# A change to a kernel

A Trainium2 kernel in raw Bass. Each change is traced through the code before it is run; then its result is given, and at the end why.

## The inputs

The reference program's inputs, by name, type and shape:

~~~text
x: float32 [100000, 128]
src: int32 [50000]
dst: int32 [50000]
edge_attr_16: float32 [50000, 16]
node_type_3: int32 [100000]
L0_gnn_Wv: float32 [128, 128]
L0_gnn_asv: float32 [128]
L0_gnn_adv: float32 [128]
L0_gnn_Wev: float32 [16, 128]
L0_gnn_aev: float32 [128]
L0_gnn_bv: float32 [128]
L0_gnn_Wr: float32 [128, 128]
L0_gnn_asr: float32 [128]
L0_gnn_adr: float32 [128]
L0_gnn_Wer: float32 [16, 128]
L0_gnn_aer: float32 [128]
L0_gnn_br: float32 [128]
L0_gnn_Wi: float32 [128, 128]
L0_gnn_asi: float32 [128]
L0_gnn_adi: float32 [128]
L0_gnn_Wei: float32 [16, 128]
L0_gnn_aei: float32 [128]
L0_gnn_bi: float32 [128]
~~~

## The kernel

This version passes the check below. Parts that the changes do not touch are left out, as marked.

~~~python
import concourse.bass as bass
from concourse import mybir
from contextlib import ExitStack
def gat_kernel(nc, x, src, dst, edge_attr, node_type, convs, out):
    fp32 = mybir.dt.float32
    i32 = mybir.dt.int32
    bf16 = mybir.dt.bfloat16
    ALU = mybir.AluOpType
    ACT = mybir.ActivationFunctionType
    X_AXIS = mybir.AxisListType.X
    N, C = x.shape
    E, ED = edge_attr.shape
    P = 128
    T = 3
    BIG = 1.0e30
    EPS = 1e-5
    TINY = 1e-16
    BJ = 8
    BLOCK = P * BJ
    FULL_BLOCKS = N // BLOCK
    TAIL_P = (N - FULL_BLOCKS * BLOCK) // BJ
    BLOCKS = FULL_BLOCKS + 1
    assert FULL_BLOCKS * BLOCK + TAIL_P * BJ == N
    SLOTS = 4
    BLOCK_LOOPS = FULL_BLOCKS // SLOTS
    U = 7
    LANE_EDGES = -(-E // (P * U * SLOTS)) * U * SLOTS
    GROUPS = LANE_EDGES // U
    FULL_LANES = E // LANE_EDGES
    LAST_LANE = E - FULL_LANES * LANE_EDGES
    assert FULL_LANES == P - 1 and 1 < LAST_LANE < LANE_EDGES
# ... lines 32 to 36 left out
    LATER = GROUPS - RING - DIRECT
# ... lines 38 to 40 left out
    ATTR_CHUNK = LANE_EDGES // 4
# ... lines 42 to 44 left out
    acc_rows = nc.dram_tensor("acc_rows", (P * LANE_EDGES, C), fp32).ap()
# ... lines 46 to 50 left out
    with ExitStack() as ctx:
# ... lines 52 to 55 left out
        def sem(name):
            return ctx.enter_context(nc.semaphore(name))
# ... lines 58 to 60 left out
        W3 = sb("W3", [P, T, C])
        WT = sb("WT", [P, T, C])
        We3 = sb("We3", [ED, T, C])
        WeT = sb("WeT", [P, T, ED])
        a_src = sb("a_src", [P, T])
        a_dst = sb("a_dst", [P, T])
        a_edge = sb("a_edge", [P, T])
        a_edge_bc = sb("a_edge_bc", [P, T, P])
        V_src = sb("V_src", [P, T])
        V_dst = sb("V_dst", [P, T])
        g_edge = sb("g_edge", [P, T, ED])
        bias_parts = sb("bias_parts", [T * REP, BJ * C], bf16)
        src_idx = sb("src_idx", [P, LANE_EDGES], i32)
        row_idx = sb("row_idx", [P, LANE_EDGES], i32)
        out_idx = sb("out_idx", [P, LANE_EDGES], i32)
        fix_idx = sb("fix_idx", [P, 1], i32)
        restart = sb("restart", [P, LANE_EDGES])
        head_end = sb("head_end", [P, LANE_EDGES])
        edge_score = sb("edge_score", [P, LANE_EDGES, T])
        M_all = sb("M_all", [P, LANE_EDGES + 1])
        S_all = sb("S_all", [P, LANE_EDGES + 1])
# ... lines 82 to 93 left out
        px = sb("px", [P, U, C])
# ... lines 95 to 101 left out
        rs = sb("rs", [P, BJ])
# ... lines 103 to 111 left out
        cols = sb("cols", [P, 6])
        cin = sb("cin", [P, 4])
        types = px[:, :, :].rearrange("p a c -> p (a c)")[:, 0:BLOCKS * BJ].bitcast(i32)\
            .rearrange("p (b j) -> p b j", j=BJ)
        dI = acc[:, 0, 0:4, :].rearrange("p a c -> p (a c)")[:, 0:LANE_EDGES].bitcast(i32)
        nI = acc[:, 1, 0:4, :].rearrange("p a c -> p (a c)")[:, 0:LANE_EDGES].bitcast(i32)
        pI = xst[:, 0, 0:4, :].rearrange("p a c -> p (a c)")[:, 0:LANE_EDGES].bitcast(i32)
        dF = xst[:, 1, 0:4, :].rearrange("p a c -> p (a c)")[:, 0:LANE_EDGES]
        nF = accT[:, 0, 0:LANE_EDGES]
        pF = accT[:, 1, 0:LANE_EDGES]
        hd = px[:, 0:4, :].rearrange("p a c -> p (a c)")[:, 0:LANE_EDGES]
        attr_c = acc[:, :, :, :].rearrange("p q u c -> p (q u c)")[:, 0:ATTR_CHUNK * ED]\
            .rearrange("p (j d) -> p j d", d=ED)
        attr_prod = accT[:, :, :].rearrange("p q n -> p (q n)")[:, 0:ATTR_CHUNK * ED]\
            .rearrange("p (j d) -> p j d", d=ED)
        ps_x = [pb("ps_x0"), pb("ps_x1")]
        ps_b = [pb("ps_b0"), pb("ps_b1")]
        ps_w = [pb("ps_w0"), pb("ps_w1")]
        banks = [*ps_w, *ps_b]
        ps_a = pb("ps_a")
        ps_o = pb("ps_o", 1024, bf16)
        s_const = sem("s_const")
        s_par = sem("s_par")
# ... lines 135 to 143 left out
        s_setT = sem("s_setT")
        s_setC = sem("s_setC")
# ... lines 146 to 172 left out
        e_rep = sem("e_rep")
        e_ohT_ps = sem("e_ohT_ps")
        e_ohT = sem("e_ohT")
        e_expo = sem("e_expo")
        e_exp = sem("e_exp")
        e_px = sem("e_px")
        e_acc = sem("e_acc")
        e_accT_ps = sem("e_accT_ps")
        e_accT = sem("e_accT")
        e_w = sem("e_w")
        e_w_used = sem("e_w_used")
        e_bsel = sem("e_bsel")
        e_bsel_used = sem("e_bsel_used")
        e_z = sem("e_z")
        e_var = sem("e_var")
        e_std = sem("e_std")
        e_norm_par = sem("e_norm_par")
        e_norm = sem("e_norm")
# ... lines 191 to 196 stand in the diff
        e_dve_a = sem("e_dve_a")
        e_dve_b = sem("e_dve_b")
        e_dve_c = sem("e_dve_c")
        e_dve_n = sem("e_dve_n")
        e_scan = sem("e_scan")
        s_dve_last = sem("s_dve_last")
        f_pe = sem("f_pe")
        f_dve = sem("f_dve")
        f_act = sem("f_act")
        f_rows = sem("f_rows")
        f_head = sem("f_head")
        f_out = sem("f_out")
        PAR_LOADS = 5 * T
        BIAS_LOADS = T
        block = ctx.enter_context(nc.Block())
        @block.sync
        def _(sp):
            def value(v):
# ... lines 215 to 231 left out
            flat = src[0:FULL_LANES * LANE_EDGES].rearrange("(p j) -> p j", j=LANE_EDGES)
            sp.dma_start(src_idx[0:112, :], flat[0:112, :]).then_inc(s_src, 16)
            sp.dma_start(src_idx[112:FULL_LANES, :], flat[112:FULL_LANES, :]).then_inc(s_src, 16)
            sp.dma_start(src_idx[FULL_LANES:P, 0:LAST_LANE],
                         src[FULL_LANES * LANE_EDGES:E].rearrange("(a j) -> a j", a=1)).then_inc(s_src, 16)
# ... lines 237 to 247 left out
            for t, (W, a_s, a_d, We, a_e, b) in enumerate(convs):
                sp.dma_start(W3[:, t, :], W).then_inc(s_par, 16)
                sp.dma_start(We3[:, t, :], We).then_inc(s_par, 16)
                for col, a in ((a_src, a_s), (a_dst, a_d), (a_edge, a_e)):
                    sp.dma_start(col[:, t:t + 1], a.rearrange("(c a) -> c a", a=1)).then_inc(s_par, 16)
            sp.wait_ge(s_pad, 7)
            first = FULL_LANES * LANE_EDGES
            for buf, shift in ((dI, 0), (nI, 1), (pI, -1)):
                body = dst[max(shift, 0):][0:FULL_LANES * LANE_EDGES].rearrange("(p j) -> p j", j=LANE_EDGES)
# ... lines 257 to 259 left out
                else:
                    sp.dma_start(buf[0:1, 1:LANE_EDGES],
                                 dst[0:LANE_EDGES - 1].rearrange("(a j) -> a j", a=1)).then_inc(s_dst, 16)
                    body = dst[LANE_EDGES - 1:first - 1].rearrange("(p j) -> p j", j=LANE_EDGES)
# ... lines 264 to 270 left out
            def node_step(b, i, k):
                known = isinstance(b, int)
                if (not known or b > 0) and (not known or b + 3 < BLOCKS):
                    load_block(b + 3, i + (1 if k > 0 else 0), (k + 3) % SLOTS, size(b + 3))
                if not known or b + 2 < BLOCKS:
                    store_rows(b + 2, (k + 2) % SLOTS, size(b + 2))
                if not known or b > 0:
                    store_out(b - 1, (k + 3) % SLOTS, size(b - 1))
            for b in range(2):
                store_rows(b, b, P)
            for b in range(SLOTS):
                node_step(b, 0, b)
            with sp.Fori(1, BLOCK_LOOPS - 1) as i:
                for k in range(SLOTS):
                    node_step(SLOTS * i + k, i, k)
            for b in range(SLOTS * (BLOCK_LOOPS - 1), BLOCKS + 1):
                node_step(b, b // SLOTS, b % SLOTS)
            kept = acc_rows.rearrange("(p j) c -> p j c", j=LANE_EDGES)
# ... lines 289 to 298 left out
            def announce(i, k):
                landed = value(16 * i)
                sp.wait_ge(s_refill[k], landed)
                sp.sem_inc(s_xs, 1)
# ... lines 303 to 306 left out
            with sp.Fori(2, LATER // SLOTS + 1) as i:
# ... lines 308 to 313 left out
            with sp.Fori(LATER // SLOTS + 1, GROUPS // SLOTS) as i:
                for k in range(SLOTS):
                    keep(SLOTS * i + k, k % 2)
            for q in range(2):
                sp.wait_ge(s_keep[q], 16 * (GROUPS // 2))
        @block.gpsimd
        def _(pool):
            pool.memset(src_idx[:, :], 0).then_inc(s_pad, 1)
            pool.memset(types[:, FULL_BLOCKS, :], 0).then_inc(s_pad, 1)
            pool.memset(ident[:, :], 0.0).then_inc(s_const, 1)
            pool.memset(own_j[:, :], 1.0).then_inc(s_const, 1)
            for v in (onehot3[:, :, :, :], bias_parts[:, :]):
                pool.memset(v, 0).then_inc(s_pad, 1)
            pool.wait_ge(s_const, 2)
            pool.affine_select(out=ident[:, :], in_=ident[:, :], compare_op=ALU.not_equal, fill=1.0,
                               base=0, pattern=[[-1, P]], channel_multiplier=1).then_inc(s_const, 1)
            pool.affine_select(out=own_j[:, :], in_=own_j[:, :], compare_op=ALU.is_ge, fill=0.0,
                               base=0, pattern=[[-T, BJ]], channel_multiplier=1).then_inc(s_const, 1)
            pool.wait_ge(s_const, 4)
            pool.affine_select(out=own_j[:, :], in_=own_j[:, :], compare_op=ALU.is_ge, fill=0.0,
                               base=T - 1, pattern=[[T, BJ]], channel_multiplier=-1).then_inc(s_const, 1)
            pool.memset(ones[:, :], 1.0).then_inc(s_const, 1)
            pool.iota(lane_base[:, :], [[0, 1]], base=-1, channel_multiplier=LANE_EDGES).then_inc(s_const, 1)
            for buf in (dI, nI, pI):
                pool.memset(buf, PAD_DST).then_inc(s_pad, 1)
            full = edge_attr[0:FULL_LANES * LANE_EDGES, :].rearrange("(p j) d -> p j d", j=LANE_EDGES)
            CHUNK_STEPS = T * (1 + ED.bit_length() - 1)
            def load_attr(c):
                lo, hi = c * ATTR_CHUNK, (c + 1) * ATTR_CHUNK
                if c == 0:
                    pool.wait_ge(s_idx, 1)
                    pool.wait_ge(s_setC, 2)
# ... lines 346 to 350 left out
                if n > 0:
                    e = FULL_LANES * LANE_EDGES + lo
                    pool.dma_start(attr_c[FULL_LANES:P, 0:n, :],
                                   edge_attr[e:e + n, :].rearrange("(a j) d -> a j d", a=1)).then_inc(s_attr, 16)
            def edge_scores(c):
# ... lines 356 to 359 left out
                for t in range(T):
                    pool.tensor_tensor(attr_prod, attr_c, g_edge[:, t, :].unsqueeze(1)
                                       .to_broadcast([P, ATTR_CHUNK, ED]), ALU.mult).then_inc(s_score, 1)
                    done += 1
                    pool.wait_ge(s_score, done)
                    half = ED // 2
                    while half:
                        into = attr_prod[:, :, 0:half] if half > 1 else edge_score[:, lo:hi, t:t + 1]
                        pool.tensor_tensor(into, attr_prod[:, :, 0:half], attr_prod[:, :, half:2 * half],
                                           ALU.add).then_inc(s_score, 1)
# ... lines 370 to 413 left out
            for g in range(RING):
# ... lines 415 to 417 left out
                if g >= 3:
                    src_landed(LATER + g - 3)
                    pool.sem_inc(s_xs, 1)
            for g in range(RING - 3, RING):
                src_landed(LATER + g)
                pool.sem_inc(s_xs, 1)
# ... lines 424 to 426 left out
            for g in range(GROUPS + LAG):
                if g < SLOTS:
                    pool.wait_ge(s_bsel_used, 2 * (BLOCKS - (BLOCKS - 1 - g) % SLOTS))
                if g < GROUPS:
# ... lines 431 to 435 left out
                if g == SLOTS:
                    for d in range(DIRECT):
                        src_landed(LATER + RING + d)
                        pool.sem_inc(s_xs, 1)
# ... lines 440 to 442 left out
                if g == GROUPS + LAG - 1:
                    pool.wait_ge(e_z, GROUPS)
                    gather(row_idx, 0, rows[:, 0, 0, :], node_rows, f_rows)
                    for q in range(2):
                        pool.wait_ge(s_keep[q], 16 * (GROUPS // 2))
# ... lines 448 to 450 left out
            for k in range(SLOTS):
                pool.wait_ge(s_sc[k], 16 * U * (GROUPS // SLOTS))
# ... lines 453 to 458 left out
        def _(pe):
            def transpose(o, i, n, eye=ident):
                return nc.tensor.transpose(o, i, eye[0:n, 0:n])
# ... lines 462 to 468 left out
                transpose(ps_o[0:T * REP, 0:p], onehot3[0:p, k % 2, :, :].rearrange("p r n -> p (r n)"), p,
                          ident_b).then_inc(s_ohT_ps, 1)
            def node_sums(b, i, k):
                p = size(b)
                pe.wait_ge(s_row_in[k], 16 * (i + 1))
                pe.wait_ge(s_ohT, b + 1)
                for h in range(2):
                    pe.wait_ge(s_bsel_used, back(2 * b, 3 - h))
                    bank = banks[2 * (k % 2) + h][0:p, :]
                    nc.tensor.matmul(bank, lhsT=onehotT[:, k % 2, 0:p],
                                     rhs=bias_parts[:, h * 4 * C:(h + 1) * 4 * C], start=True, stop=False)
                    nc.tensor.matmul(bank.rearrange("p (j c) -> p j c", c=C), lhsT=ident[0:p, 0:p],
                                     rhs=rows[0:p, k, 4 * h:4 * h + 4, 0:C], start=False, stop=True)\
                        .then_inc(s_bsel, 1)
            def node_step(b, i, k):
                node_sums(b, i, k)
                if not isinstance(b, int) or b + 1 < BLOCKS:
                    node_types(b + 1, (k + 1) % SLOTS)
# ... lines 487 to 508 stand in the diff
            def source_transposed(g, k):
                pe.wait_ge(s_staged, g + 1)
                for h, (lo, hi) in enumerate(((0, 4), (4, U))):
                    pe.wait_ge(e_accT, back(2 * g, 3 - h))
                    pe.wait_ge(e_xdT, back(2 * g, 1 - h))
                    for u in range(lo, hi):
                        last = transpose(ps_x[h][:, (u - lo) * P:(u - lo + 1) * P], xst[:, k % 2, u, :], P)
                    last.then_inc(e_xT_ps, 1)
            def source_scores(g, k):
                pe.wait_ge(e_xT, 2 * g + 2)
                pe.wait_ge(e_al_used, g)
                for u in range(U):
                    nc.tensor.matmul(ps_a[:, u * T:(u + 1) * T], lhsT=xT[:, k % 2, u * P:(u + 1) * P],
                                     rhs=V_src[:, :], start=u == 0, stop=False)
            source_transposed(0, 0)
            source_scores(0, 0)
            for b in range(SLOTS * BLOCK_LOOPS, BLOCKS):
                node_step(b, b // SLOTS, b % SLOTS)
            pe.wait_ge(s_ohT, BLOCKS)
            pe.wait_ge(s_bsel_used, 2 * BLOCKS)
            def dst_transposed(g, i, k):
                pe.wait_ge(s_gr[k], 16 * U * (i + 1))
                for h, (lo, hi) in enumerate(((0, 4), (4, U))):
                    pe.wait_ge(e_xT, 2 * g + 1 + h)
                    for u in range(lo, hi):
                        last = transpose(ps_x[h][:, (u - lo) * P:(u - lo + 1) * P], rows[:, k, u, 0:C], P)
                    last.then_inc(e_xdT_ps, 1)
            def dst_scores(g):
                pe.wait_ge(e_xdT, 2 * g + 2)
                for u in range(U):
                    last = nc.tensor.matmul(ps_a[:, u * T:(u + 1) * T], lhsT=xdT[:, u * P:(u + 1) * P],
                                            rhs=V_dst[:, :], start=False, stop=u == U - 1)
                last.then_inc(e_al, 1)
            def types_transposed(g, k):
                pe.wait_ge(e_rep, g + 1)
                pe.wait_ge(e_ohT, g)
                transpose(ps_o[0:T * REP, 0:P], onehot3[:, k % 2, :, :].rearrange("p r n -> p (r n)"), P, ident_b)\
                    .then_inc(e_ohT_ps, 1)
            def sums_transposed(g, k):
                q = k % 2
                for h, (lo, hi) in enumerate(((0, 4), (4, U))):
                    pe.wait_ge(e_xdT, 2 * g + 3 + h if not isinstance(g, int) else min(2 * g + 3 + h, 2 * GROUPS))
                    pe.wait_ge(e_acc, U * g + hi)
                    for u in range(lo, hi):
                        last = transpose(ps_x[h][:, (u - lo) * P:(u - lo + 1) * P], acc[:, q, u, :], P)
                    last.then_inc(e_accT_ps, 1)
            def apply_w(g, k, tiles):
                q = k % 2
                for u in tiles:
# ... lines 558 to 564 left out
                    nc.tensor.matmul(banks[u % 4][:, 0:T * C], lhsT=accT[:, q, u * P:(u + 1) * P],
                                     rhs=W3[:, :, :].rearrange("p t c -> p (t c)"), start=True, stop=True)\
                        .then_inc(e_w, 1)
            def biases(g, k):
                pe.wait_ge(e_ohT, g + 1)
                pe.wait_ge(e_w_used, U * g)
                for h, (lo, hi) in enumerate(((0, 4), (4, U))):
                    nc.tensor.matmul(ps_b[h][:, 0:(hi - lo) * C], lhsT=onehotT[:, k % 2, :],
                                     rhs=bias_parts[:, lo * C:hi * C], start=True, stop=True).then_inc(e_bsel, 1)
            def edge_step(g, i, k):
                known = isinstance(g, int)
                if not known or g + 1 < GROUPS:
                    dst_scores(g + 1)
                if not known or g > 0:
                    apply_w(g - 1, (k + 3) % SLOTS, (4, 5, 6))
                if not known or g < GROUPS:
                    sums_transposed(g, k)
                    biases(g, k)
                    apply_w(g, k, (0, 1))
                    if not known or g + 2 < GROUPS:
                        source_transposed(g + 2, (k + 2) % SLOTS)
                    apply_w(g, k, (2, 3))
                    if not known or g + 1 < GROUPS:
                        types_transposed(g + 1, (k + 1) % SLOTS)
                    if not known or g + 2 < GROUPS:
                        dst_transposed(g + 2, i + (1 if k >= 2 else 0), (k + 2) % SLOTS)
                        source_scores(g + 2, (k + 2) % SLOTS)
# ... lines 592 to 597 left out
            for g in range(SLOTS):
                edge_step(g, 0, g)
            with pe.Fori(1, GROUPS // SLOTS - 1) as i:
                for k in range(SLOTS):
                    edge_step(SLOTS * i + k, i, k)
            for g in range(GROUPS - SLOTS, GROUPS + 1):
                edge_step(g, g // SLOTS, g % SLOTS)
            pe.wait_ge(f_dve, 1)
            for c in range(5):
                last = transpose(ps_x[c // 4][0:1, (c % 4) * P:(c % 4 + 1) * P], cols[:, c:c + 1], P)
            last.then_inc(f_pe, 1)
            pe.wait_ge(f_dve, 3)
            nc.tensor.matmul(ps_b[0][:, :], lhsT=ones[0:1, :], rhs=xT[0:1, 1, 0:4 * P], start=True, stop=True)
            nc.tensor.matmul(ps_b[1][:, 0:1], lhsT=xT[0:1, 1, 4 * P:5 * P], rhs=ones[0:1, 0:1],
                             start=True, stop=True).then_inc(f_pe, 1)
            transpose(ps_w[0][:, 0:P], acc[:, (GROUPS - 1) % 2, U - 1, :], P)
# ... lines 614 to 619 left out
            pe.wait_ge(f_dve, 4)
            nc.tensor.matmul(ps_w[1][:, 0:T * C], lhsT=accT[:, 0, 0:P], rhs=W3[:, :, :].rearrange("p t c -> p (t c)"),
                             start=True, stop=True).then_inc(f_pe, 1)
            pe.wait_ge(f_act, 3)
            nc.tensor.matmul(ps_a[:, 0:C], lhsT=onehotT[:, 0, :], rhs=bias_parts[:, 0:C],
                             start=True, stop=True).then_inc(f_pe, 1)
        @block.scalar
        def _(act):
            def copy(o, i):
                return nc.scalar.activation(o, i, ACT.Copy)
            def normalise(zz, q, first, n, p, done):
                for j in range(n):
                    last = nc.scalar.activation(zz[0:p, j, :], zz[0:p, j, :], ACT.Identity,
                                                bias=nbias[0:p, q, first + j:first + j + 1],
                                                scale=rstd[0:p, q, first + j:first + j + 1])
                last.then_inc(done, 1)
# ... lines 636 to 660 left out
            def node_step(b, i, k):
                known = isinstance(b, int)
                if not known or b > 0:
                    deviations(b - 1, (k + 3) % SLOTS)
                if not known or b + 1 < BLOCKS:
                    types_out(b + 1, (k + 1) % SLOTS)
                if not known or b + 2 < BLOCKS:
                    rows_types(b + 2, i + (1 if k >= 2 else 0), (k + 2) % SLOTS)
                    types_copied(b + 2, (k + 2) % SLOTS)
                if not known or b > 0:
                    layer_norm(b - 1, (k + 3) % SLOTS)
# ... lines 672 to 676 left out
            for b in range(SLOTS):
                node_step(b, 0, b)
            with act.Fori(1, BLOCK_LOOPS) as i:
                for k in range(SLOTS):
                    node_step(SLOTS * i + k, i, k)
# ... lines 682 to 687 left out
            def source_out(g, k):
                act.wait_ge(e_al, back(g, 1))
                for h, (lo, hi) in enumerate(((0, 4), (4, U))):
                    act.wait_ge(e_xT_ps, 2 * g + h + 1)
                    copy(xT[:, k % 2, lo * P:hi * P], ps_x[h][:, 0:(hi - lo) * P]).then_inc(e_xT, 1)
# ... lines 693 to 695 left out
            for b in range(SLOTS * BLOCK_LOOPS, BLOCKS + 1):
                node_step(b, b // SLOTS, b % SLOTS)
# ... lines 698 to 706 left out
            def dst_out(g):
                act.wait_ge(e_al, g)
                for h, (lo, hi) in enumerate(((0, 4), (4, U))):
                    act.wait_ge(e_xdT_ps, 2 * g + h + 1)
                    copy(xdT[:, lo * P:hi * P], ps_x[h][:, 0:(hi - lo) * P]).then_inc(e_xdT, 1)
            def acc_out(g, k, h):
# ... lines 713 to 716 left out
                copy(accT[:, k % 2, lo * P:hi * P], ps_x[h][:, 0:(hi - lo) * P]).then_inc(e_accT, 1)
# ... lines 718 to 721 left out
            def weighted(g, k):
# ... lines 723 to 725 left out
                for u in range(U):
                    nc.scalar.activation(px[:, u, :], xst[:, q, u, :], ACT.Copy,
# ... lines 728 to 735 left out
            def edge_step(g, i, k):
                known = isinstance(g, int)
                if not known or g >= 2:
                    edge_std(g - 2, (k + 2) % SLOTS)
                if not known or g + 2 < GROUPS:
                    stage(g + 2, (g + 2) % RING, (k + 2) % SLOTS)
                if not known or g < GROUPS:
                    acc_out(g, k, 0)
                if not known or g >= 2:
                    edge_norm(g - 2, (k + 2) % SLOTS)
                if not known or g < GROUPS:
                    acc_out(g, k, 1)
                if not known or g + 2 < GROUPS:
                    source_out(g + 2, (k + 2) % SLOTS)
                if not known or g + 1 < GROUPS:
                    types_copied(g + 1, i + (1 if k == SLOTS - 1 else 0), (k + 1) % SLOTS)
                    weights(g + 1, (k + 1) % SLOTS)
                if not known or g + 2 < GROUPS:
                    dst_out(g + 2)
                if not known or g + 1 < GROUPS:
                    weighted(g + 1, (k + 1) % SLOTS)
                    types_out(g + 1, (k + 1) % SLOTS)
# ... lines 758 to 764 left out
            for g in range(SLOTS):
                edge_step(g, 0, g)
            with act.Fori(1, GROUPS // SLOTS - 1) as i:
                for k in range(SLOTS):
                    edge_step(SLOTS * i + k, i, k)
            for g in range(GROUPS - SLOTS, GROUPS + 2):
                edge_step(g, g // SLOTS, g % SLOTS)
            act.wait_ge(f_dve, 2)
# ... lines 773 to 777 left out
            act.wait_ge(f_dve, 5)
            nc.scalar.activation(std[:, 0, 0:1], st[:, 0, 4, 0:1], ACT.Sqrt, bias=eps[:, :]).then_inc(f_act, 1)
            act.wait_ge(f_dve, 6)
            act.wait_ge(s_sc[0], 16 * U * (GROUPS // SLOTS))
            normalise(z[:, 0], 0, 0, 1, P, f_act)
        @block.vector
        def _(dve):
            tt = nc.vector.tensor_tensor
            ts = nc.vector.tensor_scalar
            stt = nc.vector.scalar_tensor_tensor
            class Order:
                def __init__(self, sem, base, total=None):
                    self.sem, self.base, self.total, self.n = sem, base, total, 0
                def done(self, instruction):
                    instruction.then_inc(self.sem, 1)
                    self.n += 1
                    return self.base + self.n
                def wait(self):
                    dve.wait_ge(self.sem, self.base + self.n)
                def link(self, instruction):
                    self.done(instruction)
                    self.wait()
                def end(self):
                    assert self.total in (None, self.n), self.n
            o = Order(s_dve_setup, 0)
            for v, value in ((eps[:, :], EPS), (M_all[:, 0:1], -BIG), (S_all[:, 0:1], 0.0),
                             (stats[:, :, :, :], 0.0)):
                o.done(nc.vector.memset(v, value))
            dve.wait_ge(s_const, 7)
            o.link(nc.vector.tensor_copy(ident_b[:, :], ident[:, :]))
            dve.wait_ge(s_bias, 16 * BIAS_LOADS)
            dve.wait_ge(s_pad, 4)
            for r in range(3):
                o.link(nc.vector.tensor_copy(bias_split[:, r, :], bias_rows[:, :]))
                if r < 2:
                    o.link(tt(bias_rows[:, :], bias_rows[:, :], bias_split[:, r, :], ALU.subtract))
                o.done(tt(bias_parts[r * REP:r * REP + BJ * T, :].rearrange("p (j c) -> p j c", c=C),
                          bias_split[:, r, :].unsqueeze(1).to_broadcast([BJ * T, BJ, C]),
                          own_j[:, :].unsqueeze(2).to_broadcast([BJ * T, BJ, C]), ALU.mult))
            o.wait()
            dve.wait_ge(s_types, 32)
            one = lambda t: onehot_all[:, :, :].rearrange("p b (j t) -> p b j t", t=T)[:, :, :, t]
            o.done(ts(one(0), types[:, :, :], 0.0, None, ALU.is_equal))
            o.done(ts(one(1), types[:, :, :], 1.0, None, ALU.is_equal))
# ... lines 822 to 828 stand in the diff
                dve.wait_ge(s_setT, 1)
                o.done(nc.vector.tensor_copy(WT[:, :, :].rearrange("p t c -> p (t c)"), ps_x[0][:, 0:T * C]))
# ... lines 831 to 855 stand in the diff
                o.done(nc.vector.tensor_copy(head_end[:, last:], hd[:, last:]))
                o.done(nc.vector.tensor_reduce(rs[:, 0:1], hd, X_AXIS, ALU.add))
# ... lines 858 to 863 stand in the diff
                o.done(tt(inner, inner, hd[:, last:], ALU.mult))
                o.wait()
                o.done(tt(nF, nF, pF, ALU.mult))
                o.done(ts(ends_here, inner, -1.0, 1.0, ALU.mult, ALU.add))
                o.wait()
                o.done(ts(nF, nF, -float(SKIP), float(SKIP), ALU.mult, ALU.add))
                o.done(tt(fix, ends_here, carries, ALU.mult))
                o.wait()
                o.done(tt(out_idx[:, :], nF, dF, ALU.add))
                o.done(ts(fix, fix, -float(SKIP), float(SKIP), ALU.mult, ALU.add))
                o.done(ts(row_idx[:, :], dF, float(N - 1), None, ALU.min))
                o.wait()
                o.link(tt(fix_idx[:, :], fix, dF[:, 0:1], ALU.add))
                dve.sem_inc(s_idx, 1)
            def block_statistics(o, zz, q, tiles, p):
                for j in tiles:
                    o.done(nc.vector.bn_stats(stats[0:p, q, j, :], zz[0:p, j, :]))
            def variances(o, q, n, done):
                o.wait()
# ... lines 883 to 885 left out
                o.done(tt(v(0), f(1), f(4), ALU.add))
                o.done(tt(v(2), f(2), f(5), ALU.add))
                o.wait()
                o.link(stt(v(3), v(1), 0.25, v(1), ALU.mult, ALU.mult))
                stt(v(4), v(2), 1.0 / C, v(3), ALU.mult, ALU.add).then_inc(done, 1)
            def norm_scale(o, q, n):
                o.done(nc.vector.reciprocal(rstd[:, q, 0:n], std[:, q, 0:n]))
            def norm_bias(o, q, n, done):
                o.wait()
                stt(nbias[:, q, 0:n], st[:, q, 0, 0:n], -0.5, rstd[:, q, 0:n], ALU.mult, ALU.mult)\
                    .then_inc(done, 1)
            def node_step(b, i, k):
                known = isinstance(b, int)
                this, last = not known or b < BLOCKS, not known or b > 0
                p = P if not known or b < FULL_BLOCKS else TAIL_P
                q = k % 2
                scale_order = Order(s_node_np, b - 1, 1)
                order = Order(s_node_st, 12 * b, 12)
                def residual(h):
                    dve.wait_ge(s_bsel, 2 * b + h + 1)
                    stt(z[0:p, k, 4 * h:4 * h + 4, :],
                        banks[2 * q + h][0:p, :].rearrange("p (j c) -> p j c", c=C), 0.0,
                        rows[0:p, k, 4 * h:4 * h + 4, 0:C], ALU.max, ALU.add).then_inc(s_bsel_used, 1)
                if this:
                    dve.wait_ge(s_out[k], 16 * i)
                    dve.wait_ge(s_row_in[k], 16 * (i + 1))
                    residual(0)
                if last:
                    dve.wait_ge(s_std, b)
                    norm_scale(scale_order, 1 - q, BJ)
                if this:
                    residual(1)
                if last:
                    norm_bias(scale_order, 1 - q, BJ, s_norm_par)
                if this:
                    dve.wait_ge(s_bsel_used, 2 * b + 1)
                    block_statistics(order, z[:, k], q, range(4), p)
                    dve.wait_ge(s_bsel_used, 2 * b + 2)
# ... lines 924 to 934 stand in the diff
                node_step(b, b // SLOTS, b % SLOTS)
            dve.wait_ge(s_norm, BLOCKS)
            dve.wait_ge(s_score, 61)
            for k in range(SLOTS):
                dve.wait_ge(s_out[k], 16 * ((BLOCKS - 1 - k) // SLOTS + 1))
            nc.vector.memset(acc[:, 1, U - 1, :], 0.0).then_inc(e_zero, 1)
            dve.wait_ge(e_zero, 1)
            def columns(t, g, n=U):
                return t[:, bass.ds(g * U, n)]
            def exponents(g, i, k, o, part):
                q = k % 2
                sc = score[:, q, 0:U]
                M_new = M_all[:, bass.ds(g * U + 1, U)]
                if part == 0:
                    dve.wait_ge(s_gr[k], 16 * U * (i + 1))
                    dve.wait_ge(e_al, g + 1)
                    tt(prod[:, q, 0:U, :], ps_a[:, 0:U * T].rearrange("p (j t) -> p j t", t=T),
                       edge_score[:, bass.ds(g * U, U), :], ALU.add).then_inc(e_al_used, 1)
                    return
                if part == 1:
                    dve.wait_ge(e_al_used, g + 1)
                    o.done(tt(prod[:, q, 0:U, :], prod[:, q, 0:U, :], rows[:, k, 0:U, C:ROW], ALU.mult))
                    return
                o.wait()
                if part == 2:
                    o.done(nc.vector.tensor_reduce(sc, prod[:, q, 0:U, :], X_AXIS, ALU.add))
                elif part == 3:
                    o.done(stt(sc, sc, 0.2, sc, ALU.mult, ALU.max))
                elif part == 4:
                    o.done(nc.vector.tensor_tensor_scan(M_new, columns(restart, g), sc, columns(M_all, g, 1),
                                                        ALU.add, ALU.max))
                elif part == 5:
                    o.done(tt(expo[:, q, 0, :], columns(M_all, g), columns(restart, g), ALU.add))
# ... lines 968 to 971 left out
            def state_sums(g, q):
                dve.wait_ge(e_exp, g + 1)
                nc.vector.tensor_tensor_scan(S_all[:, bass.ds(g * U + 1, U)], fp[:, q, 0, :], fp[:, q, 1, :],
                                             columns(S_all, g, 1), ALU.mult, ALU.add).then_inc(e_scan, 1)
            def add_source(g, q, u):
# ... lines 977 to 979 left out
                stt(acc[:, q, u, :], before, fp[:, q, 0, u:u + 1], px[:, u, :], ALU.mult, ALU.add)\
                    .then_inc(e_acc, 1)
            def divisors(g, k, o, part):
                q = k % 2
                if part == 0:
                    dve.wait_ge(e_scan, g + 1)
                    o.done(ts(rs[:, 0:U], S_all[:, bass.ds(g * U + 1, U)], TINY, None, ALU.add))
                elif part == 1:
                    o.wait()
                    o.done(nc.vector.reciprocal(rs[:, 0:U], rs[:, 0:U]))
                else:
                    o.wait()
                    o.done(tt(kk[:, q, :, :], rows[:, k, 0:U, C:ROW],
                              rs[:, 0:U].unsqueeze(2).to_broadcast([P, U, T]), ALU.mult))
            def residuals(g, k, h):
                lo, hi = (0, 4) if h == 0 else (4, U)
                dve.wait_ge(e_bsel, 2 * g + h + 1)
                tt(z[:, k, lo:hi, :], ps_b[h][:, 0:(hi - lo) * C].rearrange("p (j c) -> p j c", c=C),
                   rows[:, k, lo:hi, 0:C], ALU.add).then_inc(e_bsel_used, 1)
            def edge_step(g, i, k):
                known = isinstance(g, int)
                this, last = not known or g < GROUPS, not known or 0 < g <= GROUPS
                before, ahead = not known or g > 1, not known or g + 1 < GROUPS
                q, lk, nk = k % 2, (k + 3) % SLOTS, (k + 1) % SLOTS
                ni = i + (1 if k == SLOTS - 1 else 0)
                sums = Order(e_dve_b, 3 * g, 3)
                norm = Order(e_dve_n, g - 2, 1)
                outs = Order(e_dve_c, 25 * (g - 1), 25)
                expos = Order(e_dve_a, 6 * (g + 1), 6)
# ... lines 1009 to 1012 left out
                if last:
# ... lines 1014 to 1016 left out
                for r, (tiles, t) in enumerate(rounds):
                    if this and 1 <= r <= U:
                        add_source(g, q, r - 1)
                    for u in tiles if last else ():
# ... lines 1021 to 1024 left out
                        ins = stt(z[:, lk, u, :], banks[u % 4][:, t * C:(t + 1) * C], kk[:, 1 - q, u, t:t + 1],
                                  z[:, lk, u, :], ALU.mult, ALU.add)
# ... lines 1027 to 1039 left out
                if last:
                    dve.wait_ge(e_w_used, U * g)
                    stt(z[:, lk, 0:U, :], z[:, lk, 0:U, :], 0.0, rows[:, lk, 0:U, 0:C], ALU.max, ALU.add)\
                        .then_inc(e_z, 1)
                if ahead:
                    exponents(g + 1, ni, nk, expos, 1)
                if this:
                    dve.wait_ge(s_sc[k], 16 * U * i)
                    residuals(g, k, 0)
                if ahead:
                    exponents(g + 1, ni, nk, expos, 2)
                if this:
                    residuals(g, k, 1)
                if last:
                    dve.wait_ge(e_z, g)
                for u in range(U):
                    if ahead and u < 5:
                        exponents(g + 1, ni, nk, expos, 3 + u)
                    if last:
# ... lines 1059 to 1064 stand in the diff
            for g in range(SLOTS):
                edge_step(g, 0, g)
# ... lines 1067 to 1083 stand in the diff
            headMx, headSx = row[:, 5 * P:6 * P], row[:, 6 * P:7 * P]
            factor = lambda j: xT[0:1, 0, j * P:(j + 1) * P]
            expd = lambda j: xT[0:1, 1, j * P:(j + 1) * P]
            dve.wait_ge(f_pe, 1)
            o.done(nc.vector.tensor_copy(row[:, 0:4 * P], ps_x[0][0:1, :]))
            o.done(ts(through, ps_x[1][0:1, 0:P], -1.0, BIG, ALU.add, ALU.mult))
            o.done(nc.vector.memset(Kbuf[:, 0:1], -BIG))
            o.done(nc.vector.memset(Sbuf[:, 0:1], 0.0))
            o.wait()
            o.link(nc.vector.tensor_tensor_scan(Kbuf[:, 1:], through, tailM, -BIG, ALU.add, ALU.max))
            o.link(tt(factor(0), Kbuf[:, 0:P], through, ALU.add))
            o.link(tt(factor(0), factor(0), Kbuf[:, 1:], ALU.subtract))
            o.link(tt(factor(1), tailM, Kbuf[:, 1:], ALU.subtract))
            o.link(tt(headMx, Kbuf[:, 0:P], headM, ALU.max))
            o.link(tt(factor(2), Kbuf[:, 0:P], headMx, ALU.subtract))
            o.link(tt(factor(3), headM, headMx, ALU.subtract))
            dve.sem_inc(f_dve, 1)
            dve.wait_ge(f_act, 1)
            o.link(tt(tailS, tailS, expd(1), ALU.mult))
            o.link(nc.vector.tensor_tensor_scan(Sbuf[:, 1:], expd(0), tailS, 0.0, ALU.mult, ALU.add))
# ... lines 1104 to 1118 stand in the diff
            o.link(tt(bc(1), ps_w[0][:, 0:P], bc(1), ALU.mult))
            o.link(nc.vector.tensor_tensor_scan(carry[:, 1:], bc(0), bc(1), 0.0, ALU.mult, ALU.add))
            o.link(tt(bc(3), ps_w[0][:, P:2 * P], bc(3), ALU.mult))
            o.link(tt(bc(2), carry[:, 0:P], bc(2), ALU.mult))
            o.link(tt(whole, bc(2), bc(3), ALU.add))
            dve.sem_inc(f_dve, 1)
            dve.wait_ge(f_rows, 16)
            o.link(ts(kk[:, 0, 0, :], rows[:, 0, 0, C:ROW], rs[:, 0:1], None, ALU.mult))
            dve.wait_ge(f_pe, 6)
            dve.wait_ge(s_sc[0], 16 * U * (GROUPS // SLOTS))
            o.link(tt(z[:, 0, 0, :], ps_a[:, 0:C], rows[:, 0, 0, 0:C], ALU.add))
            for t in range(T):
                o.link(stt(z[:, 0, 0, :], ps_w[1][:, t * C:(t + 1) * C], kk[:, 0, 0, t:t + 1], z[:, 0, 0, :],
                           ALU.mult, ALU.add))
            o.link(stt(z[:, 0, 0, :], z[:, 0, 0, :], 0.0, rows[:, 0, 0, 0:C], ALU.max, ALU.add))
            block_statistics(o, z[:, 0], 0, (0,), P)
            variances(o, 0, 1, f_dve)
            dve.wait_ge(f_act, 4)
            norm_scale(o, 0, 1)
            norm_bias(o, 0, 1, f_dve)
# ... lines 1139 to 1156 left out
~~~

## The check

Each version is built for the chip and then run in the instruction-level simulator with its race detector on. The run must end, and the outputs must be finite and agree with the reference within bounds. A version can fail by a data race, a semaphore race, a deadlock, NaN or inf, wrong values, a read of memory that it has not written, or a refusal by the build. The simulator fills memory that was never written with NaN and refuses most reads of bytes that still belong to an earlier tile.

## Change 1, to the kernel above

~~~diff
--- before.py
+++ after.py
@@ -191,6 +191,7 @@
         s_dve_setup = sem("s_dve_setup")
         s_dve_par = sem("s_dve_par")
         s_dve_flags = sem("s_dve_flags")
+        s_dve_states = sem("s_dve_states")
         s_node_st = sem("s_node_st")
         s_node_np = sem("s_node_np")
         e_zero = sem("e_zero")
@@ -487,22 +488,24 @@
             node_types(0, 0)
             for b in range(SLOTS):
                 node_step(b, 0, b)
-            pe.wait_ge(s_const, 6)
-            pe.wait_ge(s_par, 16 * PAR_LOADS)
-            for t in range(T):
-                transpose(ps_x[0][:, t * C:(t + 1) * C], W3[:, t, :], P)
-            for t in range(T):
-                last = transpose(ps_x[1][:, t * ED:(t + 1) * ED], We3[:, t, :], ED)
-            last.then_inc(s_setT, 1)
-            pe.wait_ge(s_setC, 1)
-            for t in range(T):
-                nc.tensor.matmul(ps_a[:, t:t + 1], lhsT=WT[:, t, :], rhs=a_src[:, t:t + 1], start=True, stop=True)
-                nc.tensor.matmul(ps_a[:, T + t:T + t + 1], lhsT=WT[:, t, :], rhs=a_dst[:, t:t + 1],
-                                 start=True, stop=True)
-                last = nc.tensor.matmul(ps_a[:, 64 + t * ED:64 + (t + 1) * ED], lhsT=a_edge_bc[:, t, :],
-                                        rhs=WeT[:, t, :], start=True, stop=True)
-            last.then_inc(s_setT, 1)
-            pe.wait_ge(s_setC, 2)
+                if b == 1:
+                    pe.wait_ge(s_const, 6)
+                    pe.wait_ge(s_par, 16 * PAR_LOADS)
+                    for t in range(T):
+                        transpose(ps_x[0][:, t * C:(t + 1) * C], W3[:, t, :], P)
+                    for t in range(T):
+                        last = transpose(ps_x[1][:, t * ED:(t + 1) * ED], We3[:, t, :], ED)
+                    last.then_inc(s_setT, 1)
+                if b == 3:
+                    pe.wait_ge(s_setC, 1)
+                    for t in range(T):
+                        nc.tensor.matmul(ps_a[:, t:t + 1], lhsT=WT[:, t, :], rhs=a_src[:, t:t + 1], start=True, stop=True)
+                        nc.tensor.matmul(ps_a[:, T + t:T + t + 1], lhsT=WT[:, t, :], rhs=a_dst[:, t:t + 1],
+                                         start=True, stop=True)
+                        last = nc.tensor.matmul(ps_a[:, 64 + t * ED:64 + (t + 1) * ED], lhsT=a_edge_bc[:, t, :],
+                                                rhs=WeT[:, t, :], start=True, stop=True)
+                    last.then_inc(s_setT, 1)
+                    pe.wait_ge(s_setC, 2)
             with pe.Fori(1, BLOCK_LOOPS) as i:
                 for k in range(SLOTS):
                     node_step(SLOTS * i + k, i, k)
@@ -822,7 +825,7 @@
             o.wait()
             o.link(tt(one(2), one(0), one(1), ALU.add))
             ts(one(2), one(2), -1.0, 1.0, ALU.mult, ALU.add).then_inc(s_onehots, 1)
-            def transformed_parameters(o):
+            def transposed_parameters(o):
                 dve.wait_ge(s_par, 16 * PAR_LOADS)
                 for t in range(T):
                     o.done(ts(a_edge_bc[:, t, :], ones[:, :], a_edge[:, t:t + 1], None, ALU.mult))
@@ -831,25 +834,27 @@
                 o.wait()
                 nc.vector.tensor_copy(WeT[:, :, :].rearrange("p t c -> p (t c)"), ps_x[1][:, 0:T * ED])\
                     .then_inc(s_setC, 1)
+            def projections(o):
                 dve.wait_ge(s_setT, 2)
                 o.done(nc.vector.tensor_copy(V_src[:, :], ps_a[:, 0:T]))
                 o.done(nc.vector.tensor_copy(V_dst[:, :], ps_a[:, T:2 * T]))
                 o.wait()
                 nc.vector.tensor_copy(g_edge[:, :, :].rearrange("p t c -> p (t c)"), ps_a[:, 64:64 + T * ED])\
                     .then_inc(s_setC, 1)
+            last = LANE_EDGES - 1
+            carries, inner, ends_here, fix = (cin[:, c:c + 1] for c in range(4))
             def edge_flags(o):
                 dve.wait_ge(s_dst, 16 * 9)
                 for f, i in ((dF, dI), (nF, nI), (pF, pI)):
                     o.done(nc.vector.tensor_copy(f, i))
                 o.wait()
-                last = LANE_EDGES - 1
-                carries, inner, ends_here, fix = (cin[:, c:c + 1] for c in range(4))
                 o.done(ts(hd, dF, dF[:, 0:1], None, ALU.is_equal))
                 o.done(tt(carries, pF[:, 0:1], dF[:, 0:1], ALU.is_equal))
                 o.done(tt(restart[:, :], pF, dF, ALU.not_equal))
                 o.wait()
                 o.done(ts(restart[:, :], restart[:, :], -BIG, None, ALU.mult))
                 o.done(tt(pF, nF, dF, ALU.not_equal))
+            def head_flags(o):
                 o.wait()
                 o.done(nc.vector.memset(restart[:, 0:1], -BIG))
                 o.done(tt(head_end[:, 0:last], hd[:, 0:last], pF[:, 0:last], ALU.mult))
@@ -858,6 +863,7 @@
                 o.done(tt(cols[:, 4:5], carries, hd[:, last:], ALU.mult))
                 o.done(ts(nF, hd, carries, None, ALU.mult))
                 o.done(ts(inner, pF[:, last:], -1.0, 1.0, ALU.mult, ALU.add))
+            def edge_indices(o):
                 o.wait()
                 o.done(tt(head_idx[:, :], lane_base[:, :], rs[:, 0:1], ALU.add))
                 o.done(ts(nF, nF, -1.0, 1.0, ALU.mult, ALU.add))
@@ -924,11 +930,20 @@
                     block_statistics(order, z[:, k], q, range(4, BJ), p)
                     variances(order, q, BJ, s_var)
                     order.end()
-            for b in range(SLOTS):
-                node_step(b, 0, b)
-            transformed_parameters(Order(s_dve_par, 0))
-            edge_flags(Order(s_dve_flags, 0))
-            with dve.Fori(1, BLOCK_LOOPS) as i:
+            par, flags = Order(s_dve_par, 0), Order(s_dve_flags, 0)
+            for b in range(2 * SLOTS):
+                node_step(b, b // SLOTS, b % SLOTS)
+                if b == 1:
+                    transposed_parameters(par)
+                if b == 2:
+                    edge_flags(flags)
+                if b == 3:
+                    head_flags(flags)
+                if b == 4:
+                    projections(par)
+                if b == 5:
+                    edge_indices(flags)
+            with dve.Fori(2, BLOCK_LOOPS) as i:
                 for k in range(SLOTS):
                     node_step(SLOTS * i + k, i, k)
             for b in range(SLOTS * BLOCK_LOOPS, BLOCKS + 1):
@@ -1059,6 +1074,13 @@
                         block_statistics(outs, z[:, lk], 1 - q, (u,), P)
                 if last:
                     variances(outs, 1 - q, U, e_var)
+            def lane_states(o):
+                hM = px[:, 0:4, :].rearrange("p a c -> p (a c)")[:, 0:LANE_EDGES]
+                for c, v in ((2, M_all), (3, S_all)):
+                    o.link(tt(hM, v[:, 1:], head_end[:, :], ALU.mult))
+                    o.link(nc.vector.tensor_reduce(cols[:, c:c + 1], hM, X_AXIS, ALU.add))
+                    o.link(nc.vector.tensor_copy(cols[:, c - 2:c - 1], v[:, LANE_EDGES:]))
+                dve.sem_inc(f_dve, 1)
             o = Order(e_dve_a, 0)
             for part in range(8):
                 exponents(0, 0, 0, o, part)
@@ -1067,17 +1089,14 @@
             with dve.Fori(1, GROUPS // SLOTS - 1) as i:
                 for k in range(SLOTS):
                     edge_step(SLOTS * i + k, i, k)
-            for g in range(GROUPS - SLOTS, GROUPS + 2):
+            for g in range(GROUPS - SLOTS, GROUPS):
+                edge_step(g, g // SLOTS, g % SLOTS)
+            lane_states(Order(s_dve_states, 0))
+            for g in range(GROUPS, GROUPS + 2):
                 edge_step(g, g // SLOTS, g % SLOTS)
             o = Order(s_dve_last, 0)
             dve.wait_ge(e_z, GROUPS)
             dve.wait_ge(e_accT, 2 * GROUPS)
-            hM = px[:, 0:4, :].rearrange("p a c -> p (a c)")[:, 0:LANE_EDGES]
-            for c, v in ((2, M_all), (3, S_all)):
-                o.link(tt(hM, v[:, 1:], head_end[:, :], ALU.mult))
-                o.link(nc.vector.tensor_reduce(cols[:, c:c + 1], hM, X_AXIS, ALU.add))
-                o.link(nc.vector.tensor_copy(cols[:, c - 2:c - 1], v[:, LANE_EDGES:]))
-            dve.sem_inc(f_dve, 1)
             row = xst[0:1, 0, :, :].rearrange("p a c -> p (a c)")
             tailM, tailS, headM, headS, through = (row[:, c * P:(c + 1) * P] for c in range(5))
             Kbuf, Sbuf = xT[0:1, 0, 512:512 + P + 1], xT[0:1, 0, 704:704 + P + 1]
@@ -1104,15 +1123,14 @@
             o.link(tt(headSx, Sbuf[:, 0:P], expd(2), ALU.mult))
             o.link(tt(headS, headS, expd(3), ALU.mult))
             o.link(tt(headS, headS, headSx, ALU.add))
-            o.link(ts(headS, headS, TINY, None, ALU.add))
-            o.link(nc.vector.reciprocal(expd(4), headS))
+            o.link(ts(expd(4), headS, TINY, None, ALU.add))
             dve.sem_inc(f_dve, 1)
             dve.wait_ge(f_pe, 2)
             bc = lambda j: xT[:, 0, j * P:(j + 1) * P]
             carry = px[:, 0:2, :].rearrange("p a c -> p (a c)")[:, 0:P + 1]
             whole = accT[:, 0, 0:P]
             o.done(nc.vector.tensor_copy(xT[:, 0, 0:4 * P], ps_b[0][:, :]))
-            o.done(nc.vector.tensor_copy(rs[:, 0:1], ps_b[1][:, 0:1]))
+            o.done(nc.vector.reciprocal(rs[:, 0:1], ps_b[1][:, 0:1]))
             o.done(nc.vector.memset(carry[:, 0:1], 0.0))
             o.wait()
             dve.wait_ge(f_pe, 3)
~~~

### Trace

1. The diff, hunk by hunk.
- New semaphore `s_dve_states`.
- PE setup: the transposes of `W3` and `We3` into `ps_x` move into the static loop after `node_step(1)`. The `ps_a` matmuls and `pe.wait_ge(s_setC, 2)` move under `if b == 3`, after `node_step(3)`.
- DVE `transformed_parameters` splits into `transposed_parameters` (`a_edge_bc`, `WT`, `WeT`, `s_setC` +1) and `projections` (`V_src`, `V_dst`, `g_edge`, `s_setC` +1).
- `edge_flags` splits into `edge_flags`, `head_flags` and `edge_indices`. `last` and the `cin` views move outward.
- The DVE node loop becomes static for b = 0..7 with the five pieces after b = 1, 2, 3, 4, 5. Its Fori now starts at 2.
- `lane_states` is new as a function. It uses `px`, `M_all`, `S_all`, `head_end`, `cols` and `f_dve`, and runs between edge steps GROUPS-1 and GROUPS. The old copy is removed.
- The tail: `expd(4)` takes the sum with TINY, and the reciprocal moves to the read of `ps_b[1]`.

2. PE program order, static part. `node_types(0, 0)` comes first, then `node_step(0)` and `node_step(1)`. Each runs `node_sums(b)`, whose second matmul per half ends in `.then_inc(s_bsel, 1)`. After b = 1, `s_bsel` can reach 4. Then come the waits `s_const >= 6` and `s_par >= 16 * PAR_LOADS`. Pool makes seven `s_const` increments, and SP issues 5 loads for each of T = 3 layers, 15 in all, so both are reachable. The six transposes follow and `s_setT` becomes 1. Then `node_step(2)` and `node_step(3)` bring `s_bsel` to 8.

3. DVE program order to the first split. `node_step(0)` and `node_step(1)` wait for `s_bsel` 1, 2, 3, 4, all supplied by step 2. `transposed_parameters(par)` then waits for the parameters and for `s_setT >= 1`, supplied before PE's b = 2. It raises `s_setC` to 1. PE does not need `s_setC` until after its b = 3, so this piece and PE do not block each other.

4. DVE b = 2 and b = 3. `residual(h)` waits for `s_bsel` 5, 6, 7, 8. PE supplies these from `node_sums(2)` and `node_sums(3)`, which stand before its `s_setC` waits. PE's `s_bsel_used` waits use `back(2 * b, 3 - h)`, whose definition is left out, but the names and four banks point to reuse after two blocks, which DVE supplies in order. `edge_flags` waits for `s_dst >= 144`. SP issues those loads before its node loop, after `s_pad >= 7`; Pool makes 1+1+2+3 = 7 pad increments. That part can proceed.

5. PE after b = 3: `pe.wait_ge(s_setC, 1)` is met by step 3. The nine `ps_a` matmuls run and the last makes `s_setT` 2. Then comes `pe.wait_ge(s_setC, 2)`. Who makes `s_setC` 2? The printed second increment is the `g_edge` copy in `projections`. It is called under `if b == 4`, which stands after `node_step(b, b // SLOTS, b % SLOTS)` in the same loop body. So DVE must finish issuing `node_step(4)` first.

6. Can DVE pass `node_step(4)` while PE stands at `s_setC >= 2`? With b = 4, i = 1, k = 0, `this` is true. `residual(0)` executes `dve.wait_ge(s_bsel, 2 * b + h + 1)` with value 9. PE has made only 2 * 4 = 8 increments. The ninth belongs to `node_sums(4)`, the first trip of `with pe.Fori(1, BLOCK_LOOPS)`, placed after the `s_setC` wait in PE's stream. Engines run their own streams in order and meet only through semaphores, so neither wait can be passed by a later instruction. PE waits for DVE's `projections`; DVE waits for PE's `node_sums(4)`. The cycle is closed.

7. Could something else break it? The old DVE order called the whole of `transformed_parameters` after b = 3, before block 4, so `s_setC` 2 needed no ninth `s_bsel`. No printed line on Pool, SP or ACT increments `s_setC` or `s_bsel`; Pool only waits `s_setC >= 2`. The `if b == 3` indentation includes the wait, so it is not deferred past the Fori. No timing changes this.

8. The flag split, briefly. `head_flags` begins with `o.wait()` on the shared `flags` order, so the `pF` write is complete before its reads. `edge_indices` also begins with `o.wait()`. `hd` overlaps `types`, whose reads precede the link on `one(2)`. That suspicion closes.

9. `lane_states` overwrites `px` tiles 0..3. ACT's last `weighted` is for GROUPS-1 and its output is what `add_source` consumes; the waits in `add_source` are left out. `S_all` is covered by `dve.wait_ge(e_scan, g + 1)` in `divisors`, though its call site is left out. After `f_dve` 1, PE writes `ps_x` without the old `e_accT` guard. PE's own `apply_w` needs `accT` first, but its waits are left out too. Nothing here shows a fault.

10. The reciprocal reads PSUM fp32 into `rs` on VectorE, a legal access, and gives the inverse of the same broadcast sum. `expd(4)` is linked before `f_dve` rises. Values should agree.

11. Weighing: the one finding is certain on every schedule. PE should stop at `s_setC >= 2` with value 1, and DVE at `s_bsel >= 9` with value 8, before any edge work begins. The others would only matter later. The forecast is a deadlock.

Verdict before the run: it deadlocks (chance of passing: 2 in 100).

### Result

The version deadlocked.

~~~text
DeadlockException: Deadlock detected!
simulate(): machine quiescent with 17 timeline(s) still parked — deadlock:
  core 0 I-4625: parked on SemWait { wait: SyncWait { sync_type: semaphore, id: 113, ant_name: Some("s_setC"), wait_mode: sem_ge_imm, wait_value: Some(2), wait_reg: None }, receive_overhead_ns: 12 }
  core 0 I-6986: parked on SemWait { wait: SyncWait { sync_type: semaphore, id: 131, ant_name: Some("s_bsel"), wait_mode: sem_ge_imm, wait_value: Some(9), wait_reg: None }, receive_overhead_ns: 7 }
  core 0 I-771: parked on SemWait { wait: SyncWait { sync_type: semaphore, id: 114, ant_name: Some("s_idx"), wait_mode: sem_ge_imm, wait_value: Some(1), wait_reg: None }, receive_overhead_ns: 8 }
[cut]
~~~

## Trying a fix

Steps 5 and 6 found this: I-4625 is PE at `s_setC` 2, and I-6986 is DVE at `s_bsel` 9, before `projections`. The wait guards `V_src` and `ps_a`, both first touched again in `source_scores(0, 0)`, so it belongs before the first source calls.

~~~diff
--- before.py
+++ after.py
@@ -506,5 +506,4 @@
                                                 rhs=WeT[:, t, :], start=True, stop=True)
                     last.then_inc(s_setT, 1)
-                    pe.wait_ge(s_setC, 2)
             with pe.Fori(1, BLOCK_LOOPS) as i:
                 for k in range(SLOTS):
@@ -524,4 +523,5 @@
                     nc.tensor.matmul(ps_a[:, u * T:(u + 1) * T], lhsT=xT[:, k % 2, u * P:(u + 1) * P],
                                      rhs=V_src[:, :], start=u == 0, stop=False)
+            pe.wait_ge(s_setC, 2)
             source_transposed(0, 0)
             source_scores(0, 0)
~~~

PE can now issue `node_sums(4)`, so DVE passes `s_bsel` 9 and reaches `projections`, whose `s_setT` 2 is already supplied. The printed node code leaves `ps_a` alone until the moved wait. The risks are later reuse of `px` or `xst` under left-out waits, since the indices now finish after block 5 and `lane_states` runs earlier. The printed orders support both, so a pass is likely. Chance of passing: 87 in 100.

The patched version passed the check.

The run confirms that moving the wait removes the deadlock; the patched version was not run on a chip. It cures the fault and keeps each part of the change, though no run tested the other hunks alone. The try's "both first touched again in `source_scores(0, 0)`" holds for the tensor queue; `projections` touches both earlier. The wait could also stand between `source_transposed(0, 0)` and `source_scores(0, 0)`. The try's "The printed orders support both" goes too far, because waits on which the reuse of `px` and `xst` rests are left out; for these the passing run is the evidence.

## Why change 1 failed

The rule comes from the code: the increment that a wait needs must not stand, in another engine's stream, behind a wait that can be satisfied only by an instruction that stands after the first wait, whether directly or through further engines.

Before the change `transformed_parameters` ran wholly before block 4, which protected the same wait. A chip would hang too: unsatisfiable waits are a hang cause that the Trainium skill names under "Debugging Trainium Hangs".

The trace in hindsight. The forecast was right. Steps 5 and 6 decided it, and they hold.

Step 4 rested on a guess about `back`, whose definition is left out. Step 9 rested on the unseen waits of `add_source` and `apply_w` and on the unseen call of `divisors`. Step 10 calls the sum broadcast, but the matmul into `ps_b[1][:, 0:1]` moves one sum of the row to each partition; its conclusion about the values is not changed by that. The deadlock came before any edge step, so the first result settles nothing there. The patched version keeps `lane_states` and the moved reciprocal, and it passed, so the simulator found no fault behind the doubts of steps 8 to 10.

To carry over. When one engine's setup is spread over steps of a pipelined loop, compare the step after which each increment is issued with the step at which the other engine waits for it, and count the semaphores each needs from the other to get there. A wait that guards only a later use of data or of a buffer may stand anywhere ahead of that use where it closes no such cycle.
